# A change to a kernel

A Trainium2 kernel in Tile for eight cores. Each change is traced through the code before it is run; then its result is given, and at the end why.

## The inputs

From the reference program:

~~~python
kernel_name = 'mk_prb_d1_jaxref_r8_b8db9f'
~~~

The reference program's inputs, by name, type and shape, before any split over the cores:

~~~text
L0_attn_x: bfloat16 [4, 512, 256]
L0_attn_Wq: bfloat16 [256, 256]
L0_attn_Wk: bfloat16 [256, 16]
L0_attn_Wv: bfloat16 [256, 16]
L0_attn_Wo: bfloat16 [256, 256]
L0_attn_bo: bfloat16 [256]
L0_ffn_router_w: bfloat16 [256, 64]
L0_ffn_router_bias: bfloat16 [64]
L0_ffn_wg: bfloat16 [64, 256, 64]
L0_ffn_wu: bfloat16 [64, 256, 64]
L0_ffn_wd: bfloat16 [64, 64, 256]
L0_ffn_swg: bfloat16 [2, 256, 256]
L0_ffn_swu: bfloat16 [2, 256, 256]
L0_ffn_swd: bfloat16 [2, 256, 256]
~~~

## The kernel

This version passes the check below.

~~~python
import numpy as np
import ml_dtypes
import concourse.bass as bass
import concourse.tile as tile
from concourse import mybir
from concourse.libnrt import (
    PhysicalAddress,
    get_dma_mask_from_physical,
    logical_to_physical_core_id,
)
F32 = mybir.dt.float32
BF16 = mybir.dt.bfloat16
ALU = mybir.AluOpType
ACTF = mybir.ActivationFunctionType
AX = mybir.AxisListType
BF = ml_dtypes.bfloat16
def input_shard_spec():
    return {
        "L0_attn_x": (("core_a", "core_b"), None, None),
        "L0_attn_Wq": (None, "hbm"),
        "L0_attn_Wo": ("hbm", None),
        "L0_ffn_wg": ("hbm", None, None),
        "L0_ffn_wu": ("hbm", None, None),
        "L0_ffn_wd": ("hbm", None, None),
        "L0_ffn_swg": ("hbm", None, None),
        "L0_ffn_swu": ("hbm", None, None),
        "L0_ffn_swd": ("hbm", None, None),
    }
def _constants():
    ident = np.eye(128, dtype=np.float32)
    q = np.arange(128)[:, None] % 64
    sel = (np.arange(64)[None, :] > q).astype(np.float32)
    kk = np.arange(128)[:, None]
    j = np.arange(64)[None, :]
    mask_t = np.where((kk > j) & (kk <= j + 64), 3e38, 0.0)
    before = np.zeros((128, 64), np.float32)
    before[17::32] = -1e9
    packed = np.concatenate([ident, sel, mask_t, before], axis=1).astype(BF)
    inv = np.exp(-np.log(np.float32(10000.0)) * (np.arange(0, 8, 2, dtype=np.float32) / 8)).astype(np.float32)
    pos = np.arange(512, dtype=np.float32)
    th = (pos[:, None] * inv[None, :]).astype(np.float64)
    c, s = np.cos(th), np.sin(th)
    tab = np.concatenate([c, c, np.ones((512, 8)), -s, s], axis=1).astype(np.float32)
    tab = tab.reshape(4, 128, 24).transpose(1, 0, 2).copy()
    return packed, tab
def kernel(tc: tile.TileContext, ins: dict, outs: list) -> None:
    nc = tc.nc
    x, Wq, Wk, Wv, Wo, bo = (ins["L0_attn_" + n] for n in ("x", "Wq", "Wk", "Wv", "Wo", "bo"))
    rw, rb, wg, wu, wd, swg, swu, swd = (
        ins["L0_ffn_" + n]
        for n in ("router_w", "router_bias", "wg", "wu", "wd", "swg", "swu", "swd")
    )
    out = outs[0]
    packed_np, tab_np = _constants()
    packed_d = nc.inline_tensor(packed_np, name="packed_c")
    tab_d = nc.inline_tensor(tab_np, name="rope_c")
    with (
        tc.sbuf_pool(name="main", bufs=1) as mp,
        tc.sbuf_pool(name="ffn", bufs=3) as fp,
        tc.psum_pool(name="psf", bufs=4) as psf,
        tc.psum_pool(name="psa", bufs=4) as psa,
    ):
        def T(shape, dt, name):
            return mp.tile(shape, dt, name=name)
        xs = T([128, 4, 256], BF16, "xs")
        consts = T([128, 320], BF16, "consts")
        wqk = T([128, 2, 144], BF16, "wqk")
        def load_x(eng, h):
            eng.dma_start(
                xs[:, 2 * h : 2 * h + 2, :],
                x[0, h * 256 : h * 256 + 256].rearrange("(i p) d -> p i d", p=128),
            )
        load_x(nc.sync, 0)
        nc.scalar.dma_start(consts[:], packed_d[:])
        load_x(nc.sync, 1)
        nc.scalar.dma_start(wqk[:, :, 0:128], Wq.rearrange("(p k) c -> p k c", k=2))
        nc.gpsimd.dma_start(wqk[:, :, 128:144], Wk.rearrange("(p k) c -> p k c", k=2))
        tab = T([128, 4, 24], F32, "tab")
        nc.gpsimd.dma_start(tab[:], tab_d[:])
        ident = consts[:, 0:128]
        sel = consts[:, 128:192].bitcast(mybir.dt.uint16)
        maskt = consts[:, 192:256]
        before = consts[:, 256:320]
        wr = T([128, 2, 64], BF16, "wr")
        nc.sync.dma_start(wr[:], rw.rearrange("(p k) e -> p k e", k=2))
        wv = T([128, 2, 16], BF16, "wv")
        nc.sync.dma_start(wv[:], Wv.rearrange("(p k) c -> p k c", k=2))
        rbt = T([128, 64], BF16, "rbt")
        nc.sync.dma_start(rbt[:], rb[:].partition_broadcast(128))
        me = nc.sync.partition_id()
        mine = bass.ds((nc.vector.partition_id() % 2) * 32, 32)
        swg_s = T([128, 2, 256], BF16, "swg_s")
        swu_s = T([128, 2, 256], BF16, "swu_s")
        swd_s = T([128, 2, 256], BF16, "swd_s")
        wu_s = [T([128, 2, 16, 64], BF16, f"wu_s{a}") for a in range(2)]
        wg_s = [T([128, 2, 16, 64], BF16, f"wg_s{a}") for a in range(2)]
        wd_s = [T([128, 8, 256], BF16, f"wd_s{a}") for a in range(2)]
        wo_s = T([128, 256], BF16, "wo_s")
        bo_b = T([128, 256], BF16, "bo_b")
        nc.sync.dma_start(swu_s[:], swu[0].rearrange("(p k) h -> p k h", k=2))
        def load_up(dst, src, a):
            for k in range(2):
                nc.sync.dma_start(
                    dst[a][:, k, :, :],
                    src[a * 16 : a * 16 + 16].rearrange("e (p k) f -> k p e f", k=2)[k],
                )
        load_up(wu_s, wu, 0)
        load_up(wu_s, wu, 1)
        nc.sync.dma_start(bo_b[:], bo[:].partition_broadcast(128))
        nc.sync.dma_start(swg_s[:], swg[0].rearrange("(p k) h -> p k h", k=2))
        load_up(wg_s, wg, 0)
        load_up(wg_s, wg, 1)
        nc.sync.dma_start(wo_s[:], Wo[:, :])
        nc.sync.dma_start(swd_s[:], swd[0].rearrange("(s p) d -> p s d", p=128))
        for a in range(2):
            nc.sync.dma_start(
                wd_s[a][:],
                wd[a * 16 : a * 16 + 16].rearrange("e (fi t) d -> (e fi) t d", fi=8),
            )
        xnT = T([128, 2, 576], BF16, "xnT")
        qpad = T([128, 4, 8, 32], BF16, "qpad")
        kpad = T([128, 4, 4, 32], BF16, "kpad")
        mpad = T([128, 8, 4, 32], BF16, "mpad")
        kT = T([128, 576], BF16, "kT")
        vsb = T([128, 8, 20], BF16, "vsb")
        ones = T([128, 128], BF16, "ones")
        mhalf = T([128, 2], F32, "mhalf")
        warm = T([128, 2], F32, "warm")
        nc.gpsimd.memset(mhalf[:], -0.5)
        nc.scalar.activation(warm[:], mhalf[:], ACTF.Exp)
        nc.gpsimd.memset(ones[:], 1.0)
        nc.gpsimd.memset(xnT[:, :, 0:64], 0.0)
        nc.gpsimd.tensor_copy(kT[:, 0:64], before)
        nc.gpsimd.memset(vsb[:, :, 16:17], 1.0)
        zero = T([128, 512], BF16, "zero")
        nc.vector.memset(zero[:], 0.0)
        nc.vector.memset(mpad[:], 0.0)
        nc.vector.memset(qpad[:], 0.0)
        nc.vector.memset(qpad[:, :, :, 17:18], 1.0)
        nc.vector.memset(kpad[:], 0.0)
        ra = [T([128, 2, 9, 16], F32, f"ra{ip}") for ip in range(2)]
        rbm = [T([128, 2, 9, 16], F32, f"rbm{ip}") for ip in range(2)]
        for ip in range(2):
            nc.vector.memset(rbm[ip][:, :, :, 8:16], 0.0)
        nc.vector.memset(kpad[:, :, :, 16:17], 4.0)
        hot = psf.tile([128, 512], F32, name="hot", tag="f")
        for _ in range(5):
            nc.tensor.matmul(hot[:], zero[:, 0:128], zero[:], start=True, stop=True)
        st = T([128, 4, 6], F32, "st")
        mv = T([128, 4, 2], F32, "mv")
        rstd = T([128, 4], F32, "rstd")
        nmr = T([128, 4], F32, "nmr")
        vpe = T([128, 4], F32, "vpe")
        negm = T([128, 4], F32, "negm")
        xn = T([128, 4, 256], BF16, "xn")
        xT = T([128, 2, 512], BF16, "xT")
        plg = psa.tile([128, 448], F32, name="plg", tag="sc")
        pv = plg[:, 320:448].rearrange("p (b d) -> p b d", d=16)
        plg = plg[:, 0:320].rearrange("p (i e) -> p i e", e=64)
        wqc = T([128, 2, 144], BF16, "wqc")
        wq_h = wqc[:].rearrange("p k (h d) -> p k h d", d=16)
        tabr = T([128, 4, 24], F32, "tabr")
        cT = [T([128, 512], BF16, f"cT{a}") for a in range(2)]
        pqs_ = []
        def turn(src, dst, off, ip):
            pt = psf.tile([128, 2, 2, 128], BF16, name="ptx", tag="f")
            for ii in range(2):
                for k in range(2):
                    nc.tensor.transpose(
                        pt[:, k, ii, :],
                        src[:, ip * 2 + ii, :].rearrange("p (d k) -> p k d", k=2)[:, k, :],
                        ident,
                    )
            nc.scalar.copy(
                dst[:, :, off + ip * 256 : off + 256 + ip * 256], pt[:].rearrange("p k i t -> p k (i t)")
            )
        def proj(ip):
            pq = psa.tile([128, 2, 216], F32, name="pq", tag="sc")
            pqs_.append(pq)
            for ii in range(2):
                i = ip * 2 + ii
                for k in range(2):
                    xk = xT[:, k, i * 128 : 128 + i * 128]
                    nc.tensor.matmul(
                        pq[:, ii, 0:144], xk, wqc[:, k, :],
                        start=ii + k == 0, stop=k == 1, skip_group_check=True,
                    )
                    nc.tensor.matmul(
                        pq[:, ii, 144:216].rearrange("p (h s d) -> p h s d", s=2, d=4),
                        xk,
                        wq_h[:, k, :, 0:8].rearrange("p h (s d) -> p h s d", s=2)[:, :, ::-1, :],
                        start=False, stop=k == 1, skip_group_check=True,
                    )
            for i in (2 * ip, 2 * ip + 1):
                for k in range(2):
                    nc.tensor.matmul(
                        plg[:, i, :], xT[:, k, i * 128 : (i + 1) * 128], wr[:, k, :], start=k == 0, stop=k == 1
                    )
        def stats(h):
            hs = slice(2 * h, 2 * h + 2)
            for i in (2 * h, 2 * h + 1):
                nc.vector.bn_stats(st[:, i, :], xs[:, i, :])
            for i in (2 * h, 2 * h + 1):
                nc.vector.bn_aggr(mv[:, i, :], st[:, i, :])
            nc.vector.tensor_scalar(vpe[:, hs], mv[:, hs, 1], 1e-5, None, ALU.add)
            nc.gpsimd.tensor_tensor(rstd[:, hs], vpe[:, hs], mhalf[:], ALU.pow)
            nc.vector.tensor_scalar(negm[:, hs], mv[:, hs, 0], -1.0, None, ALU.mult)
            return nc.gpsimd.tensor_tensor(nmr[:, hs], negm[:, hs], rstd[:, hs], ALU.mult)
        def norm(i):
            nc.vector.tensor_scalar(
                xn[:, i, :], xs[:, i, :], mv[:, i, 0:1], rstd[:, i : i + 1], ALU.subtract, ALU.mult
            )
        def rope_scale(ip):
            il = slice(ip * 2, ip * 2 + 2)
            nc.vector.tensor_tensor(
                tabr[:, il, :], tab[:, il, :], rstd[:, il].unsqueeze(2).to_broadcast([128, 2, 24]), ALU.mult
            )
        def rope(ip):
            il = slice(ip * 2, ip * 2 + 2)
            pqa = pqs_[ip][:, :, 0:144].rearrange("p i (h d) -> p i h d", d=16)
            pqs = pqs_[ip][:, :, 144:216].rearrange("p i (h d) -> p i h d", d=8)
            nc.vector.tensor_tensor(
                ra[ip][:], pqa, tabr[:, il, 0:16].unsqueeze(2).to_broadcast([128, 2, 9, 16]), ALU.mult
            )
            nc.vector.tensor_tensor(
                rbm[ip][:, :, :, 0:8], pqs, tabr[:, il, 16:24].unsqueeze(2).to_broadcast([128, 2, 9, 8]), ALU.mult
            )
            nc.vector.tensor_tensor(
                kpad[:, il, :, 0:16],
                ra[ip][:, :, 8:9, :].to_broadcast([128, 2, 4, 16]),
                rbm[ip][:, :, 8:9, :].to_broadcast([128, 2, 4, 16]),
                ALU.add,
            )
            nc.vector.tensor_tensor(
                qpad[:, il, :, 0:16], ra[ip][:, :, 0:8, :], rbm[ip][:, :, 0:8, :], ALU.add
            )
        def lhs(ws, sh, t, k):
            if t < 2:
                return sh[:, k, t * 128 : (t + 1) * 128]
            a, tt = divmod(t - 2, 8)
            return ws[a][:, k, :, :].rearrange("p e (fi t) -> p (e fi) t", fi=8)[:, :, tt]
        uT = [T([128, 512], BF16, f"uT{t}") for t in range(18)]
        hT = [T([128, 512], BF16, f"hT{t}") for t in range(18)]
        def up(t, halves=(0, 1), pu=None):
            if pu is None:
                pu = psf.tile([128, 512], F32, name="pu", tag="f")
            for h in halves if t < 2 else (0,):
                cs = slice(h * 256, h * 256 + 256) if t < 2 else slice(0, 512)
                for k in range(2):
                    nc.tensor.matmul(
                        pu[:, cs], lhs(wu_s, swu_s, t, k), xnT[:, k, 64 + cs.start : 64 + cs.stop],
                        start=k == 0, stop=k == 1,
                    )
            return pu
        late = (9, 11, 13, 15, 17)
        def evac(t, pu):
            if t in late:
                nc.vector.tensor_tensor(uT[t][:], pu[:], cT[(t - 2) // 8][:], ALU.mult)
                return
            nc.scalar.copy(uT[t][:], pu[:])
            if t >= 2:
                nc.gpsimd.tensor_tensor(uT[t][:], uT[t][:], cT[(t - 2) // 8][:], ALU.mult)
        turn(xs, xT, 0, 0)
        turn(xs, xT, 0, 1)
        pcm = psa.tile([128, 144], F32, name="pcm", tag="sc")
        for k in range(2):
            nc.tensor.matmul(pcm[:], ones[:], wqk[:, k, :], start=k == 0, stop=k == 1)
        for k in range(2):
            nc.tensor.matmul(plg[:, 4, :], ones[:], wr[:, k, :], start=k == 0, stop=k == 1)
        with tc.manual_schedule(engines={mybir.EngineType.DVE, mybir.EngineType.Pool}):
            stats(0)
            pw = stats(1)
            norm(0)
            nc.scalar.activation(xn[:, 1, :], xs[:, 1, :], ACTF.Identity, bias=nmr[:, 1:2], scale=rstd[:, 1:2])
            turn(xn, xnT, 64, 0)
            nc.vector.scalar_tensor_tensor(
                wqc[:], pcm[:].unsqueeze(1).to_broadcast([128, 2, 144]), -1.0 / 256.0, wqk[:], ALU.mult, ALU.add
            )
            rope_scale(0)
            norm(2)
            norm(3)
            rope_scale(1)
            proj(0)
            rope(0)
            turn(xn, xnT, 64, 1)
            proj(1)
            rope(1)
            pus = [up(t, (0,)) for t in range(2)]
            for t in range(2):
                up(t, (1,), pus[t])
        lgs = T([128, 5, 64], F32, "lgs")
        nc.scalar.copy(lgs[:], plg)
        for b in range(8):
            for k in range(2):
                nc.tensor.matmul(
                    pv[:, b, :], xnT[:, k, b * 64 : b * 64 + 128], wv[:, k, :], start=k == 0, stop=k == 1
                )
        nc.scalar.copy(vsb[:, :, 0:16], pv)
        qT1 = [T([128, 4, 128], BF16, f"qT1{h}") for h in range(2)]
        qT2 = [T([128, 4, 128], BF16, f"qT2{h}") for h in range(2)]
        def qh(i, j):
            return qpad[:, i, 4 * j : 4 * j + 4, :].rearrange("p h d -> p (h d)")
        def turn_q(hf):
            pt = psa.tile([128, 6, 128], BF16, name="ptq", tag="sc")
            for ii in range(2):
                nc.tensor.transpose(
                    pt[:, 4 + ii, :], kpad[:, hf * 2 + ii, :, :].rearrange("p r d -> p (r d)"), ident
                )
            for ii in range(2):
                for j in range(2):
                    nc.tensor.transpose(
                        pt[:, 2 * ii : 2 * ii + 2, j * 64 : j * 64 + 64], qh(hf * 2 + ii, j), ident
                    )
            nc.scalar.mul(
                kT[:, 64 + hf * 256 : 320 + hf * 256], pt[:, 4:6, :].rearrange("p i t -> p (i t)"), 0.25
            )
            nc.scalar.copy(qT1[hf][:], pt[:, 0:4, :])
        turn_q(0)
        for t in range(2):
            evac(t, pus[t])
        turn_q(1)
        S4 = [128, 4, 64]
        lg = T(S4, F32, "lg")
        lb = T(S4, F32, "lb")
        m8 = T([128, 4, 8], F32, "m8")
        nlmax = T([128, 4], F32, "nlmax")
        ex = T(S4, F32, "ex")
        den = T([128, 4], F32, "den")
        cdup = T([128, 4, 2, 16, 8], BF16, "cdup")
        nc.gpsimd.tensor_tensor(
            lb[:], lgs[:, 4:5, :].to_broadcast(S4), nmr[:].unsqueeze(2).to_broadcast(S4), ALU.mult
        )
        nc.gpsimd.tensor_tensor(lg[:], lgs[:, 0:4, :], rstd[:].unsqueeze(2).to_broadcast(S4), ALU.mult)
        nc.gpsimd.tensor_tensor(lg[:], lg[:], lb[:], ALU.add)
        nc.gpsimd.tensor_tensor(lb[:], lg[:], rbt[:].unsqueeze(1).to_broadcast(S4), ALU.add)
        def router_top():
            nc.vector.tensor_reduce(nlmax[:], lg[:], axis=AX.X, op=ALU.max, negate=True)
            for i in range(4):
                nc.vector.max(m8[:, i, :], lb[:, i, :])
            for i in range(4):
                nc.scalar.activation(ex[:, i, :], lg[:, i, :], ACTF.Exp, bias=nlmax[:, i : i + 1])
        def router_weights():
            for i in range(4):
                nc.vector.scalar_tensor_tensor(
                    ex[:, i, :], lb[:, i, :], m8[:, i, 3:4], ex[:, i, :], ALU.is_ge, ALU.mult,
                    accum_out=den[:, i : i + 1],
                )
            nc.vector.reciprocal(den[:], den[:])
            for i in range(4):
                dst = cdup[:, i, :, :, :].rearrange("p a e f -> p (a e) f")
                src = ex[:, i, mine].unsqueeze(2).to_broadcast([128, 32, 8])
                nc.vector.tensor_scalar(dst, src, den[:, i : i + 1], None, ALU.mult)
        def router_transpose(a):
            pt = psa.tile([128, 512], BF16, name="ptc", tag="sc")
            for i in range(4):
                nc.tensor.transpose(
                    pt[:, i * 128 : (i + 1) * 128],
                    cdup[:, i, a, :, :].rearrange("p e f -> p (e f)"),
                    ident,
                )
            nc.scalar.copy(cT[a][:], pt[:])
        PT = [T([128, 4, 4, 128], BF16, f"PT{hf}") for hf in range(2)]
        asb = T([128, 8, 4, 16], BF16, "asb")
        aT = T([128, 512], BF16, "aT")
        def score_max(hf):
            for gp in (0, 2):
                ps = [psa.tile([128, 4, 128], F32, name="ps", tag="sc") for _ in range(2)]
                for bi in range(4):
                    b = hf * 4 + bi
                    for g in (gp, gp + 1):
                        nc.tensor.matmul(
                            ps[g - gp][:, bi, :],
                            qT1[hf][32 * g : 32 * g + 32, bi, :],
                            kT[32 * g : 32 * g + 32, b * 64 : b * 64 + 128],
                            start=True, stop=True,
                        )
                for g in (gp, gp + 1):
                    nc.vector.copy_predicated(
                        ps[g - gp][:, :, 64:128],
                        sel.unsqueeze(1).to_broadcast([128, 4, 64]),
                        ps[g - gp][:, :, 0:64],
                    )
                    nc.vector.tensor_reduce(
                        mpad[:, hf * 4 : hf * 4 + 4, g, 16], ps[g - gp][:, :, 64:128],
                        axis=AX.X, op=ALU.max, negate=True,
                    )
        def fold_max(hf):
            pt = psa.tile([128, 4, 2, 64], F32, name="ptm", tag="sc")
            for ii in range(2):
                for j in range(2):
                    nc.tensor.matmul(
                        pt[:, 2 * ii : 2 * ii + 2, j, :], qh(hf * 2 + ii, j), ident,
                        start=ii + j == 0, stop=False, skip_group_check=True,
                    )
            for bi in range(4):
                nc.tensor.matmul(
                    pt[:, bi, :, :],
                    mpad[:, hf * 4 + bi, :, :].rearrange("p g d -> p (g d)"),
                    ident, start=False, stop=True, skip_group_check=True,
                )
            nc.scalar.copy(qT2[hf][:], pt[:].rearrange("p b j q -> p b (j q)"))
        def probs(hf):
            for gp in (0, 2):
                ps = [psa.tile([128, 4, 128], F32, name="pst", tag="sc") for _ in range(2)]
                for bi in range(4):
                    b = hf * 4 + bi
                    for g in (gp, gp + 1):
                        nc.tensor.matmul(
                            ps[g - gp][:, bi, :],
                            kT[32 * g : 32 * g + 32, b * 64 : b * 64 + 128],
                            qT2[hf][32 * g : 32 * g + 32, bi, :],
                            start=True, stop=True,
                        )
                for g in (gp, gp + 1):
                    last = nc.scalar.activation(PT[hf][:, g, :, :], ps[g - gp][:], ACTF.Exp)
                pr = PT[hf][:, g - 1 : g + 1, :, :].rearrange("p g b (j q) -> p (g b j) q", j=2)
                nc.vector.tensor_tensor(
                    pr, pr, maskt.unsqueeze(1).to_broadcast([128, 16, 64]), ALU.min
                )
            return last
        def attend(hf):
            po = psa.tile([128, 4, 4, 17], F32, name="po", tag="sc")
            for bi in range(4):
                b = hf * 4 + bi
                for g in range(4):
                    nc.tensor.matmul(
                        po[:, bi, g, :], PT[hf][:, g, bi, :], vsb[:, b, 0:17], start=True, stop=True
                    )
            rec = T([128, 4, 4], F32, f"rec{hf}")
            nc.vector.reciprocal(rec[:], po[:, :, :, 16])
            nc.vector.tensor_tensor(
                asb[:, hf * 4 : hf * 4 + 4, :, :],
                po[:, :, :, 0:16],
                rec[:].unsqueeze(3).to_broadcast([128, 4, 4, 16]),
                ALU.mult,
            )
            pa = psa.tile([128, 4, 64], F32, name="pa", tag="sc")
            for bi in range(4):
                for j in range(2):
                    nc.tensor.matmul(
                        pa[64 * j : 64 * j + 64, bi, :],
                        asb[:, hf * 4 + bi, :, :].rearrange("p g d -> p (g d)"),
                        ident[:, 64 * j : 64 * j + 64],
                        start=True, stop=True,
                    )
            nc.scalar.copy(aT[:, hf * 256 : hf * 256 + 256], pa[:].rearrange("p b q -> p (b q)"))
        score_max(0)
        router_top()
        fold_max(0)
        score_max(1)
        router_weights()
        router_transpose(0)
        router_transpose(1)
        probs(0)
        fold_max(1)
        last_exp = probs(1)
        xh = T([128, 4, 256], F32, "xh")
        boh = T([128, 256], F32, "boh")
        recv = [T([128, 8, 256], BF16, f"recv{i}") for i in range(4)]
        with tc.issue_after(pw.ins):
            nc.gpsimd.tensor_scalar(boh[:], bo_b[:], 0.5, None, ALU.mult)
            for i in range(4):
                nc.gpsimd.tensor_scalar(xh[:, i, :], xs[:, i, :], 0.5, None, ALU.mult)
                nc.gpsimd.tensor_tensor(xh[:, i, :], xh[:, i, :], boh[:], ALU.add)
            for i in range(4):
                nc.gpsimd.memset(recv[i][:, :, :].bitcast(F32), 0.0)
        for t in range(2, 18):
            if t not in late:
                evac(t, up(t))
        outv = out.rearrange("c (i p) d -> i p c d", p=128)
        recv = [recv0[:] for recv0 in recv]
        pieces = [(0, 0, 256), (1, 0, 256), (2, 0, 256), (3, 0, 128), (3, 128, 256)]
        with tc.collective(
            replica_groups=[list(range(8))],
            shared_outs=recv,
            sems=5,
        ) as cc:
            pos = {}
            def down(n, t):
                i, lo, hi = pieces[n]
                if t == 0:
                    pos[n] = psa.tile([128, 256], F32, name=f"pout{n}", tag="sc")
                w = swd_s[:, t, lo:hi] if t < 2 else wd_s[(t - 2) // 8][:, (t - 2) % 8, lo:hi]
                nc.tensor.matmul(
                    pos[n][:, lo:hi], hT[t][:, i * 128 : i * 128 + 128], w, start=t == 0, stop=False
                )
            def project(n):
                i, lo, hi = pieces[n]
                nc.tensor.matmul(
                    pos[n][:, lo:hi], aT[:, i * 128 : i * 128 + 128], wo_s[:, lo:hi], start=False, stop=True
                )
                nc.vector.tensor_tensor(recv[i][:, 0, lo:hi], pos[n][:, lo:hi], xh[:, i, lo:hi], ALU.add)
            def exchange(first, ns):
                for arm in tc.SwitchCoreId([mybir.EngineType.Pool], n=128):
                    rank = arm.logical % 8
                    if rank == 0:
                        if first:
                            cc.wait_entry_barrier(synchronizes=[recv[3][:, 1:8, :]])
                        inc = 0
                        for r in range(1, 8):
                            src = logical_to_physical_core_id(arm.logical + r, arm.node_id_4)
                            inc += bin(get_dma_mask_from_physical(src, arm.pa.phys)).count("1")
                        for n in ns:
                            i, lo, hi = pieces[n]
                            cc.wait_inc(cc.sems[n], inc, acquire=[recv[i][:, 1:8, lo:hi]])
                    else:
                        dst = logical_to_physical_core_id(arm.logical - rank, arm.node_id_4)
                        pa = PhysicalAddress.from_phys(dst, node_id=arm.node_id_4)
                        for n in ns:
                            i, lo, hi = pieces[n]
                            cc.remote_dma(
                                recv[i][:, rank, lo:hi],
                                recv[i][:, 0, lo:hi],
                                remote_sem=cc.sems[n],
                                pid=pa.pnc,
                                routing_id=pa.rid,
                                dma_engine_mask=get_dma_mask_from_physical(arm.pa.phys, dst),
                            )
            def finish(n):
                i, lo, hi = pieces[n]
                fin = T([128, 4, hi - lo], BF16, f"fin{n}")
                r2 = recv[i].rearrange("p (c s) d -> p c s d", s=2)
                nc.vector.tensor_tensor(fin[:], r2[:, :, 0, lo:hi], r2[:, :, 1, lo:hi], ALU.add)
                with tc.If(me == 0):
                    nc.sync.dma_start(outv[i][:, :, lo:hi], fin[:])
            with tc.issue_after(last_exp.ins):
                for t in range(18):
                    pg = psf.tile([128, 512], F32, name="pg", tag="f")
                    for k in range(2):
                        nc.tensor.matmul(
                            pg[:], lhs(wg_s, swg_s, t, k), xnT[:, k, 64:576], start=k == 0, stop=k == 1
                        )
                    sg = fp.tile([128, 512], BF16, name="sg", tag="sg")
                    nc.scalar.activation(sg[:], pg[:], ACTF.Silu)
                    nc.vector.tensor_tensor(hT[t][:], sg[:], uT[t][:], ALU.mult)
                    if t in (1, 3):
                        attend(t // 2)
                    if t + 5 in late:
                        evac(t + 5, up(t + 5))
                    if t >= 2:
                        down(0, t - 2)
            down(0, 16)
            down(0, 17)
            with tc.manual_schedule(engines={mybir.EngineType.DVE, mybir.EngineType.Pool}):
                for n in range(5):
                    if n:
                        for t in range(18):
                            down(n, t)
                    project(n)
                    if n == 1:
                        exchange(True, (0, 1))
                    if n == 2:
                        finish(0)
                    if n == 3:
                        finish(1)
                exchange(False, (2, 3, 4))
                for n in (2, 3, 4):
                    finish(n)
~~~

## The check

Each version is built for the chip and then run in the instruction-level simulator with its race detector on. The run must end, and the outputs must be finite and agree with the reference within bounds. A version can fail by a data race, a semaphore race, a deadlock, NaN or inf, wrong values, a read of memory that it has not written, or a refusal by the build. The simulator fills memory that was never written with NaN and refuses most reads of bytes that still belong to an earlier tile. Tile gives a tile its slot at its first write; tiles of one tag take their slots in the order in which the code first writes them, while other ready work may be reordered; a deadlock over slots is found when the kernel is built. The race detector takes semaphore waits and drains, with what follows from them, as order. Queue order serves between TensorE's matmuls and transposes, except in the row-tile case below; on another engine it does not order a compute instruction's write after an earlier compute instruction's read, whatever the distance. It also counts as data races, when nothing orders them, two engines on one PSUM bank and 32-partition quadrant, reads included; two matmuls from different row tiles of one tiling mode into one bank and quadrant; and two Pool instructions in which different Q7 cores both read or both write the same 16 partitions, the cores being counted from each operand's start partition. A wait on an engine's compute instruction covers its earlier compute instructions. Most reads of SBUF or PSUM bytes last written under another tensor's name are refused, padding included.

## Change 1, to the kernel above

~~~diff
--- before.py
+++ after.py
@@ -1,3 +1,4 @@
+from contextlib import ExitStack
 import numpy as np
 import ml_dtypes
 import concourse.bass as bass
@@ -55,6 +56,7 @@
     packed_d = nc.inline_tensor(packed_np, name="packed_c")
     tab_d = nc.inline_tensor(tab_np, name="rope_c")
     with (
+        ExitStack() as ctx,
         tc.sbuf_pool(name="main", bufs=1) as mp,
         tc.sbuf_pool(name="ffn", bufs=3) as fp,
         tc.psum_pool(name="psf", bufs=4) as psf,
@@ -62,6 +64,11 @@
     ):
         def T(shape, dt, name):
             return mp.tile(shape, dt, name=name)
+        E = mybir.EngineType
+        ctx.enter_context(tc.manual_schedule(engines={E.PE, E.Activation, E.DVE, E.Pool}))
+        mine = bass.ds((nc.vector.partition_id() % 2) * 32, 32)
+        zero = T([128, 128], BF16, "zero")
+        nc.gpsimd.memset(zero[:], 0.0)
         xs = T([128, 4, 256], BF16, "xs")
         consts = T([128, 320], BF16, "consts")
         wqk = T([128, 2, 144], BF16, "wqk")
@@ -88,7 +95,6 @@
         rbt = T([128, 64], BF16, "rbt")
         nc.sync.dma_start(rbt[:], rb[:].partition_broadcast(128))
         me = nc.sync.partition_id()
-        mine = bass.ds((nc.vector.partition_id() % 2) * 32, 32)
         swg_s = T([128, 2, 256], BF16, "swg_s")
         swu_s = T([128, 2, 256], BF16, "swu_s")
         swd_s = T([128, 2, 256], BF16, "swd_s")
@@ -126,26 +132,26 @@
         ones = T([128, 128], BF16, "ones")
         mhalf = T([128, 2], F32, "mhalf")
         warm = T([128, 2], F32, "warm")
+        ra = [T([128, 2, 9, 16], F32, f"ra{ip}") for ip in range(2)]
+        rbm = [T([128, 2, 9, 16], F32, f"rbm{ip}") for ip in range(2)]
         nc.gpsimd.memset(mhalf[:], -0.5)
         nc.scalar.activation(warm[:], mhalf[:], ACTF.Exp)
         nc.gpsimd.memset(ones[:], 1.0)
         nc.gpsimd.memset(xnT[:, :, 0:64], 0.0)
+        nc.gpsimd.memset(vsb[:, :, 16:17], 1.0)
+        nc.gpsimd.memset(qpad[:].bitcast(F32), 0.0)
+        nc.gpsimd.memset(qpad[:, :, :, 17:18], 1.0)
+        for ip in range(2):
+            nc.gpsimd.memset(rbm[ip][:, :, :, 8:16], 0.0)
         nc.gpsimd.tensor_copy(kT[:, 0:64], before)
-        nc.gpsimd.memset(vsb[:, :, 16:17], 1.0)
-        zero = T([128, 512], BF16, "zero")
-        nc.vector.memset(zero[:], 0.0)
         nc.vector.memset(mpad[:], 0.0)
-        nc.vector.memset(qpad[:], 0.0)
-        nc.vector.memset(qpad[:, :, :, 17:18], 1.0)
         nc.vector.memset(kpad[:], 0.0)
-        ra = [T([128, 2, 9, 16], F32, f"ra{ip}") for ip in range(2)]
-        rbm = [T([128, 2, 9, 16], F32, f"rbm{ip}") for ip in range(2)]
-        for ip in range(2):
-            nc.vector.memset(rbm[ip][:, :, :, 8:16], 0.0)
         nc.vector.memset(kpad[:, :, :, 16:17], 4.0)
-        hot = psf.tile([128, 512], F32, name="hot", tag="f")
+        hot = psf.tile([128, 4, 128], F32, name="hot", tag="f")
         for _ in range(5):
-            nc.tensor.matmul(hot[:], zero[:, 0:128], zero[:], start=True, stop=True)
+            nc.tensor.matmul(
+                hot[:], zero[:], zero[:].unsqueeze(1).to_broadcast([128, 4, 128]), start=True, stop=True
+            )
         st = T([128, 4, 6], F32, "st")
         mv = T([128, 4, 2], F32, "mv")
         rstd = T([128, 4], F32, "rstd")
@@ -154,6 +160,7 @@
         negm = T([128, 4], F32, "negm")
         xn = T([128, 4, 256], BF16, "xn")
         xT = T([128, 2, 512], BF16, "xT")
+        pcm = psa.tile([128, 144], F32, name="pcm", tag="sc")
         plg = psa.tile([128, 448], F32, name="plg", tag="sc")
         pv = plg[:, 320:448].rearrange("p (b d) -> p b d", d=16)
         plg = plg[:, 0:320].rearrange("p (i e) -> p i e", e=64)
@@ -191,11 +198,6 @@
                         wq_h[:, k, :, 0:8].rearrange("p h (s d) -> p h s d", s=2)[:, :, ::-1, :],
                         start=False, stop=k == 1, skip_group_check=True,
                     )
-            for i in (2 * ip, 2 * ip + 1):
-                for k in range(2):
-                    nc.tensor.matmul(
-                        plg[:, i, :], xT[:, k, i * 128 : (i + 1) * 128], wr[:, k, :], start=k == 0, stop=k == 1
-                    )
         def stats(h):
             hs = slice(2 * h, 2 * h + 2)
             for i in (2 * h, 2 * h + 1):
@@ -252,56 +254,52 @@
                         start=k == 0, stop=k == 1,
                     )
             return pu
-        late = (9, 11, 13, 15, 17)
+        late = (7, 9, 11, 13, 15, 16, 17)
         def evac(t, pu):
             if t in late:
                 nc.vector.tensor_tensor(uT[t][:], pu[:], cT[(t - 2) // 8][:], ALU.mult)
                 return
             nc.scalar.copy(uT[t][:], pu[:])
-            if t >= 2:
-                nc.gpsimd.tensor_tensor(uT[t][:], uT[t][:], cT[(t - 2) // 8][:], ALU.mult)
+        def weigh(t):
+            nc.gpsimd.tensor_tensor(uT[t][:], uT[t][:], cT[(t - 2) // 8][:], ALU.mult)
         turn(xs, xT, 0, 0)
+        stats(0)
         turn(xs, xT, 0, 1)
-        pcm = psa.tile([128, 144], F32, name="pcm", tag="sc")
         for k in range(2):
             nc.tensor.matmul(pcm[:], ones[:], wqk[:, k, :], start=k == 0, stop=k == 1)
         for k in range(2):
             nc.tensor.matmul(plg[:, 4, :], ones[:], wr[:, k, :], start=k == 0, stop=k == 1)
-        with tc.manual_schedule(engines={mybir.EngineType.DVE, mybir.EngineType.Pool}):
-            stats(0)
-            pw = stats(1)
-            norm(0)
-            nc.scalar.activation(xn[:, 1, :], xs[:, 1, :], ACTF.Identity, bias=nmr[:, 1:2], scale=rstd[:, 1:2])
-            turn(xn, xnT, 64, 0)
-            nc.vector.scalar_tensor_tensor(
-                wqc[:], pcm[:].unsqueeze(1).to_broadcast([128, 2, 144]), -1.0 / 256.0, wqk[:], ALU.mult, ALU.add
-            )
-            rope_scale(0)
-            norm(2)
-            norm(3)
-            rope_scale(1)
-            proj(0)
-            rope(0)
-            turn(xn, xnT, 64, 1)
-            proj(1)
-            rope(1)
-            pus = [up(t, (0,)) for t in range(2)]
-            for t in range(2):
-                up(t, (1,), pus[t])
+        for i in range(4):
+            for k in range(2):
+                nc.tensor.matmul(
+                    plg[:, i, :], xT[:, k, i * 128 : (i + 1) * 128], wr[:, k, :], start=k == 0, stop=k == 1
+                )
+        stats(1)
+        norm(0)
+        nc.scalar.activation(xn[:, 1, :], xs[:, 1, :], ACTF.Identity, bias=nmr[:, 1:2], scale=rstd[:, 1:2])
         lgs = T([128, 5, 64], F32, "lgs")
         nc.scalar.copy(lgs[:], plg)
-        for b in range(8):
-            for k in range(2):
-                nc.tensor.matmul(
-                    pv[:, b, :], xnT[:, k, b * 64 : b * 64 + 128], wv[:, k, :], start=k == 0, stop=k == 1
-                )
-        nc.scalar.copy(vsb[:, :, 0:16], pv)
+        turn(xn, xnT, 64, 0)
+        nc.vector.scalar_tensor_tensor(
+            wqc[:], pcm[:].unsqueeze(1).to_broadcast([128, 2, 144]), -1.0 / 256.0, wqk[:], ALU.mult, ALU.add
+        )
+        rope_scale(0)
+        norm(2)
+        norm(3)
+        rope_scale(1)
+        proj(0)
+        turn(xn, xnT, 64, 1)
+        proj(1)
+        rope(0)
+        rope(1)
+        pus = [up(t, (0,)) for t in range(2)]
         qT1 = [T([128, 4, 128], BF16, f"qT1{h}") for h in range(2)]
         qT2 = [T([128, 4, 128], BF16, f"qT2{h}") for h in range(2)]
         def qh(i, j):
             return qpad[:, i, 4 * j : 4 * j + 4, :].rearrange("p h d -> p (h d)")
         def turn_q(hf):
-            pt = psa.tile([128, 6, 128], BF16, name="ptq", tag="sc")
+            pool, tag = ((psa, "sc"), (psf, "f"))[hf]
+            pt = pool.tile([128, 6, 128], BF16, name="ptq", tag=tag)
             for ii in range(2):
                 nc.tensor.transpose(
                     pt[:, 4 + ii, :], kpad[:, hf * 2 + ii, :, :].rearrange("p r d -> p (r d)"), ident
@@ -315,10 +313,6 @@
                 kT[:, 64 + hf * 256 : 320 + hf * 256], pt[:, 4:6, :].rearrange("p i t -> p (i t)"), 0.25
             )
             nc.scalar.copy(qT1[hf][:], pt[:, 0:4, :])
-        turn_q(0)
-        for t in range(2):
-            evac(t, pus[t])
-        turn_q(1)
         S4 = [128, 4, 64]
         lg = T(S4, F32, "lg")
         lb = T(S4, F32, "lb")
@@ -333,12 +327,14 @@
         nc.gpsimd.tensor_tensor(lg[:], lgs[:, 0:4, :], rstd[:].unsqueeze(2).to_broadcast(S4), ALU.mult)
         nc.gpsimd.tensor_tensor(lg[:], lg[:], lb[:], ALU.add)
         nc.gpsimd.tensor_tensor(lb[:], lg[:], rbt[:].unsqueeze(1).to_broadcast(S4), ALU.add)
+        def router_max():
+            nc.vector.tensor_reduce(nlmax[:], lg[:], axis=AX.X, op=ALU.max, negate=True)
+        def router_exp():
+            for i in range(4):
+                nc.scalar.activation(ex[:, i, :], lg[:, i, :], ACTF.Exp, bias=nlmax[:, i : i + 1])
         def router_top():
-            nc.vector.tensor_reduce(nlmax[:], lg[:], axis=AX.X, op=ALU.max, negate=True)
             for i in range(4):
                 nc.vector.max(m8[:, i, :], lb[:, i, :])
-            for i in range(4):
-                nc.scalar.activation(ex[:, i, :], lg[:, i, :], ACTF.Exp, bias=nlmax[:, i : i + 1])
         def router_weights():
             for i in range(4):
                 nc.vector.scalar_tensor_tensor(
@@ -351,7 +347,7 @@
                 src = ex[:, i, mine].unsqueeze(2).to_broadcast([128, 32, 8])
                 nc.vector.tensor_scalar(dst, src, den[:, i : i + 1], None, ALU.mult)
         def router_transpose(a):
-            pt = psa.tile([128, 512], BF16, name="ptc", tag="sc")
+            pt = psf.tile([128, 512], BF16, name="ptc", tag="f")
             for i in range(4):
                 nc.tensor.transpose(
                     pt[:, i * 128 : (i + 1) * 128],
@@ -362,30 +358,29 @@
         PT = [T([128, 4, 4, 128], BF16, f"PT{hf}") for hf in range(2)]
         asb = T([128, 8, 4, 16], BF16, "asb")
         aT = T([128, 512], BF16, "aT")
-        def score_max(hf):
-            for gp in (0, 2):
-                ps = [psa.tile([128, 4, 128], F32, name="ps", tag="sc") for _ in range(2)]
-                for bi in range(4):
-                    b = hf * 4 + bi
-                    for g in (gp, gp + 1):
-                        nc.tensor.matmul(
-                            ps[g - gp][:, bi, :],
-                            qT1[hf][32 * g : 32 * g + 32, bi, :],
-                            kT[32 * g : 32 * g + 32, b * 64 : b * 64 + 128],
-                            start=True, stop=True,
-                        )
+        def score_max(hf, gp):
+            ps = [psa.tile([128, 4, 128], F32, name="ps", tag="sc") for _ in range(2)]
+            for bi in range(4):
+                b = hf * 4 + bi
                 for g in (gp, gp + 1):
-                    nc.vector.copy_predicated(
-                        ps[g - gp][:, :, 64:128],
-                        sel.unsqueeze(1).to_broadcast([128, 4, 64]),
-                        ps[g - gp][:, :, 0:64],
-                    )
-                    nc.vector.tensor_reduce(
-                        mpad[:, hf * 4 : hf * 4 + 4, g, 16], ps[g - gp][:, :, 64:128],
-                        axis=AX.X, op=ALU.max, negate=True,
-                    )
+                    nc.tensor.matmul(
+                        ps[g - gp][:, bi, :],
+                        qT1[hf][32 * g : 32 * g + 32, bi, :],
+                        kT[32 * g : 32 * g + 32, b * 64 : b * 64 + 128],
+                        start=True, stop=True,
+                    )
+            for g in (gp, gp + 1):
+                nc.vector.copy_predicated(
+                    ps[g - gp][:, :, 64:128],
+                    sel.unsqueeze(1).to_broadcast([128, 4, 64]),
+                    ps[g - gp][:, :, 0:64],
+                )
+                nc.vector.tensor_reduce(
+                    mpad[:, hf * 4 : hf * 4 + 4, g, 16], ps[g - gp][:, :, 64:128],
+                    axis=AX.X, op=ALU.max, negate=True,
+                )
         def fold_max(hf):
-            pt = psa.tile([128, 4, 2, 64], F32, name="ptm", tag="sc")
+            pt = psf.tile([128, 4, 2, 64], F32, name="ptm", tag="f")
             for ii in range(2):
                 for j in range(2):
                     nc.tensor.matmul(
@@ -399,33 +394,36 @@
                     ident, start=False, stop=True, skip_group_check=True,
                 )
             nc.scalar.copy(qT2[hf][:], pt[:].rearrange("p b j q -> p b (j q)"))
-        def probs(hf):
-            for gp in (0, 2):
-                ps = [psa.tile([128, 4, 128], F32, name="pst", tag="sc") for _ in range(2)]
-                for bi in range(4):
-                    b = hf * 4 + bi
-                    for g in (gp, gp + 1):
-                        nc.tensor.matmul(
-                            ps[g - gp][:, bi, :],
-                            kT[32 * g : 32 * g + 32, b * 64 : b * 64 + 128],
-                            qT2[hf][32 * g : 32 * g + 32, bi, :],
-                            start=True, stop=True,
-                        )
+        def probs(hf, gp):
+            ps = [psa.tile([128, 4, 128], F32, name="pst", tag="sc") for _ in range(2)]
+            for bi in range(4):
+                b = hf * 4 + bi
                 for g in (gp, gp + 1):
-                    last = nc.scalar.activation(PT[hf][:, g, :, :], ps[g - gp][:], ACTF.Exp)
-                pr = PT[hf][:, g - 1 : g + 1, :, :].rearrange("p g b (j q) -> p (g b j) q", j=2)
-                nc.vector.tensor_tensor(
-                    pr, pr, maskt.unsqueeze(1).to_broadcast([128, 16, 64]), ALU.min
-                )
+                    nc.tensor.matmul(
+                        ps[g - gp][:, bi, :],
+                        kT[32 * g : 32 * g + 32, b * 64 : b * 64 + 128],
+                        qT2[hf][32 * g : 32 * g + 32, bi, :],
+                        start=True, stop=True,
+                    )
+            for g in (gp, gp + 1):
+                last = nc.scalar.activation(PT[hf][:, g, :, :], ps[g - gp][:], ACTF.Exp)
             return last
+        def window(hf, gp):
+            pr = PT[hf][:, gp : gp + 2, :, :].rearrange("p g b (j q) -> p (g b j) q", j=2)
+            nc.vector.tensor_tensor(
+                pr, pr, maskt.unsqueeze(1).to_broadcast([128, 16, 64]), ALU.min
+            )
+        po_ = [None, None]
         def attend(hf):
-            po = psa.tile([128, 4, 4, 17], F32, name="po", tag="sc")
+            po = po_[hf] = psa.tile([128, 4, 4, 17], F32, name="po", tag="sc")
             for bi in range(4):
                 b = hf * 4 + bi
                 for g in range(4):
                     nc.tensor.matmul(
                         po[:, bi, g, :], PT[hf][:, g, bi, :], vsb[:, b, 0:17], start=True, stop=True
                     )
+        def attend_norm(hf):
+            po = po_[hf]
             rec = T([128, 4, 4], F32, f"rec{hf}")
             nc.vector.reciprocal(rec[:], po[:, :, :, 16])
             nc.vector.tensor_tensor(
@@ -434,6 +432,7 @@
                 rec[:].unsqueeze(3).to_broadcast([128, 4, 4, 16]),
                 ALU.mult,
             )
+        def attend_turn(hf):
             pa = psa.tile([128, 4, 64], F32, name="pa", tag="sc")
             for bi in range(4):
                 for j in range(2):
@@ -444,29 +443,66 @@
                         start=True, stop=True,
                     )
             nc.scalar.copy(aT[:, hf * 256 : hf * 256 + 256], pa[:].rearrange("p b q -> p (b q)"))
-        score_max(0)
+        pool_work = T([128, 4, 256], F32, "xh")
+        xh = pool_work
+        boh = T([128, 256], F32, "boh")
+        recv = [T([128, 8, 256], BF16, f"recv{i}") for i in range(4)]
+        def residual(i):
+            nc.gpsimd.tensor_scalar(xh[:, i, :], xs[:, i, :], 0.5, None, ALU.mult)
+            nc.gpsimd.tensor_tensor(xh[:, i, :], xh[:, i, :], boh[:], ALU.add)
+        for i in range(4):
+            nc.gpsimd.memset(recv[i][:, :, :].bitcast(F32), 0.0)
+        nc.gpsimd.tensor_scalar(boh[:], bo_b[:], 0.5, None, ALU.mult)
+        residual(0)
+        residual(1)
+        turn_q(0)
+        for t in range(2):
+            up(t, (1,), pus[t])
+        for b in range(8):
+            for k in range(2):
+                nc.tensor.matmul(
+                    pv[:, b, :], xnT[:, k, b * 64 : b * 64 + 128], wv[:, k, :], start=k == 0, stop=k == 1
+                )
+        nc.scalar.copy(vsb[:, :, 0:16], pv)
+        evac(0, pus[0])
+        evac(1, pus[1])
+        router_max()
+        score_max(0, 0)
+        turn_q(1)
+        router_exp()
+        score_max(0, 2)
         router_top()
+        def ups(*ts):
+            for t in ts:
+                evac(t, up(t))
+        ups(2, 3, 4)
         fold_max(0)
-        score_max(1)
+        ups(5)
+        probs(0, 0)
         router_weights()
+        ups(6)
+        probs(0, 2)
+        score_max(1, 0)
         router_transpose(0)
         router_transpose(1)
-        probs(0)
+        score_max(1, 2)
+        for t in range(2, 7):
+            weigh(t)
+        ups(8, 10, 12)
+        window(0, 0)
+        window(0, 2)
         fold_max(1)
-        last_exp = probs(1)
-        xh = T([128, 4, 256], F32, "xh")
-        boh = T([128, 256], F32, "boh")
-        recv = [T([128, 8, 256], BF16, f"recv{i}") for i in range(4)]
-        with tc.issue_after(pw.ins):
-            nc.gpsimd.tensor_scalar(boh[:], bo_b[:], 0.5, None, ALU.mult)
-            for i in range(4):
-                nc.gpsimd.tensor_scalar(xh[:, i, :], xs[:, i, :], 0.5, None, ALU.mult)
-                nc.gpsimd.tensor_tensor(xh[:, i, :], xh[:, i, :], boh[:], ALU.add)
-            for i in range(4):
-                nc.gpsimd.memset(recv[i][:, :, :].bitcast(F32), 0.0)
-        for t in range(2, 18):
-            if t not in late:
-                evac(t, up(t))
+        ups(14)
+        probs(1, 0)
+        probs(1, 2)
+        attend(0)
+        attend_norm(0)
+        for t in (8, 10, 12, 14):
+            weigh(t)
+        residual(2)
+        residual(3)
+        window(1, 0)
+        window(1, 2)
         outv = out.rearrange("c (i p) d -> i p c d", p=128)
         recv = [recv0[:] for recv0 in recv]
         pieces = [(0, 0, 256), (1, 0, 256), (2, 0, 256), (3, 0, 128), (3, 128, 256)]
@@ -523,36 +559,51 @@
                 nc.vector.tensor_tensor(fin[:], r2[:, :, 0, lo:hi], r2[:, :, 1, lo:hi], ALU.add)
                 with tc.If(me == 0):
                     nc.sync.dma_start(outv[i][:, :, lo:hi], fin[:])
-            with tc.issue_after(last_exp.ins):
-                for t in range(18):
-                    pg = psf.tile([128, 512], F32, name="pg", tag="f")
-                    for k in range(2):
-                        nc.tensor.matmul(
-                            pg[:], lhs(wg_s, swg_s, t, k), xnT[:, k, 64:576], start=k == 0, stop=k == 1
-                        )
-                    sg = fp.tile([128, 512], BF16, name="sg", tag="sg")
-                    nc.scalar.activation(sg[:], pg[:], ACTF.Silu)
-                    nc.vector.tensor_tensor(hT[t][:], sg[:], uT[t][:], ALU.mult)
-                    if t in (1, 3):
-                        attend(t // 2)
-                    if t + 5 in late:
-                        evac(t + 5, up(t + 5))
-                    if t >= 2:
-                        down(0, t - 2)
-            down(0, 16)
-            down(0, 17)
-            with tc.manual_schedule(engines={mybir.EngineType.DVE, mybir.EngineType.Pool}):
-                for n in range(5):
-                    if n:
-                        for t in range(18):
-                            down(n, t)
-                    project(n)
-                    if n == 1:
-                        exchange(True, (0, 1))
-                    if n == 2:
-                        finish(0)
-                    if n == 3:
-                        finish(1)
-                exchange(False, (2, 3, 4))
-                for n in (2, 3, 4):
-                    finish(n)
+            pgs = {}
+            def gate(t):
+                pgs[t] = psf.tile([128, 512], F32, name="pg", tag="f")
+                for k in range(2):
+                    nc.tensor.matmul(
+                        pgs[t][:], lhs(wg_s, swg_s, t, k), xnT[:, k, 64:576], start=k == 0, stop=k == 1
+                    )
+            def hidden(t):
+                sg = fp.tile([128, 512], BF16, name="sg", tag="sg")
+                nc.scalar.activation(sg[:], pgs[t][:], ACTF.Silu)
+                nc.vector.tensor_tensor(hT[t][:], sg[:], uT[t][:], ALU.mult)
+            extra = {4: 7, 6: 9, 8: 11, 10: 13, 12: 15, 13: 16, 14: 17}
+            for t in range(22):
+                if t < 18:
+                    gate(t)
+                if t == 3:
+                    attend_turn(0)
+                if t == 4:
+                    attend(1)
+                    attend_norm(1)
+                if t in extra:
+                    evac(extra[t], up(extra[t]))
+                if t == 5:
+                    attend_turn(1)
+                if t >= 3 and t - 3 < 18:
+                    hidden(t - 3)
+                if t >= 5 and t < 18:
+                    down(0, t - 5)
+            for t in range(13):
+                down(1, t)
+            for t in range(13, 18):
+                down(0, t)
+            for t in range(13, 18):
+                down(1, t)
+            for n in range(5):
+                if n > 1:
+                    for t in range(18):
+                        down(n, t)
+                project(n)
+                if n == 1:
+                    exchange(True, (0, 1))
+                if n == 2:
+                    finish(0)
+                if n == 3:
+                    finish(1)
+            exchange(False, (2, 3, 4))
+            for n in (2, 3, 4):
+                finish(n)
~~~

### Trace

1. Hunks in order.
 - An `ExitStack` holds `manual_schedule` over PE, Activation, DVE and Pool for the whole body. `mine` moves up. `zero` shrinks to [128,128] and is set on Pool.
 - The memsets of `qpad`, `rbm` and `vsb` column 16 go to Pool. `hot` becomes [128,4,128].
 - `pcm` comes before `plg` in tag "sc". The router matmuls leave `proj`.
 - `late` becomes (7,9,11,13,15,16,17), and `weigh` is split from `evac`.
 - `ptq` for half 1, `ptc` and `ptm` move to tag "f".
 - `score_max`, `probs` and `attend` are split. `recv` memsets, `boh`, `residual(0)` and `residual(1)` move up.
 - The gate loop is pipelined: `gate(t)`, `hidden(t-3)`, `down(0,t-5)`. Pieces 0 and 1 interleave. The `issue_after` blocks go.

2. Do the operands stay legal? `qpad[:].bitcast(F32)` has an innermost run of 32 bf16, giving 16 words, and zero has the same bits. `hot` is 4*128*4 = 2048 bytes, one bank. Its moving operand has 512 columns with a zero step, and a source may repeat. All new Pool work touches SBUF only. `weigh` works on `uT` and `cT`, both SBUF. These are legal.

3. Who writes first? `zero` is set before `hot` is multiplied. `qpad` is zeroed, then column 17 is set, and `rope` writes 0:16. `rbm` columns 8:16 are set on Pool and 0:8 by `rope` on DVE before the adds. `kT[:, 0:64]` comes from `before`, and `turn_q` writes 64:320 and 320:576. Score block b=3 reads 192:320, inside the first half, so `score_max(0,0)` may precede `turn_q(1)`. Block b=7 reads 448:576, after `turn_q(1)`. `lgs` reads `plg` columns 0:320: slice 4 and slices 0 to 3 are all multiplied before it. Every byte has a writer.

4. Does the shared bank of `plg` and `pv` lose sums? Each group closes before the next start, and a start clears bits, not data. `pv` follows the `lgs` copy, and same-bank accesses of two engines within one tensor are serialized. The two halves of `pus` are likewise separate groups, the first being complete when the second starts. `pos[0]` and `pos[1]` interleave, but they are separate tiles in separate banks. No sum is lost.

5. Tag "sc", four slots, PE order: `pcm`, `plg`, `pq0`, `pq1`. `ptq` of half 0 takes the slot of `pcm`, released by the `wqc` instruction, which DVE issues before either `rope`. `score_max(0,0)` needs two slots, and `rope(0)` and `rope(1)` free both `pq`. `score_max(0,2)` needs two more: `ptq` is freed by the `qT1` copy and `plg` by the `vsb` copy, both earlier on ACT. `probs(0,0)` and `probs(0,2)` take the slots of the two score pairs. `score_max(1,0)` waits for the Exp of `probs(0,0)`, whose ACT predecessors include evacs of earlier `up` calls and the `qT2` copy of `fold_max(0)`, all earlier in the code. `score_max(1,2)` waits for the Exp of `probs(0,2)`. `probs(1,*)` waits for DVE reduces that precede `window(0,*)`. `po` and `pa` follow the Exps. No wait points forward.

6. Tag "f" before the gates: `hot`, four `ptx`, and two `pus`, where the fifth to seventh reuse `hot` and the first two `ptx`. `ptq` of half 1 can use the slot of a `ptx` already copied. `pu2`, `pu3`, `pu4`, `ptm`, `pu5`, `pu6` are each evacuated by ACT in the same order. `ptc` needs `cdup` from `router_weights`. DVE runs that before `score_max(1,0)`, and its `ex` comes from `router_exp`, early on ACT. This closes.

7. Gate loop, first trips. Gates 0 to 3 fill four slots. At t=3 `hidden(0)` is issued, and `gate(4)` waits for its Silu. At t=4 `pgs` 1,2,3,4 are live and `up(7)` comes in code before `hidden(1)`. Can that deadlock? `up(7)` waits for Silu 1. On ACT, Silu 1 follows Silu 0, because `evac(7)` is on DVE. It reads `pgs[1]`, already written, and writes the second of three `sg` slots. It needs nothing from `up(7)`. Engine streams are separate, so PE resumes.

8. Middle and last trips. At t=6 `up(9)` waits for Silu 3, which needs the `sg` of Silu 0, freed by DVE multiply 0. That multiply precedes `attend_norm(1)` and `evac(7)` on DVE. In general, `up` at trip t needs Silu t-3, which needs multiply t-6. It was issued at trip t-3, behind only DVE work already issued. At t=12 `up(15)` waits for Silu 9 and multiply 6. At t=13 `gate(13)` can use the slot of `pu15` after DVE evacuates it, and `up(16)` needs Silu 10 and multiply 7. At t=14 `up(17)` needs Silu 11 and multiply 8. Had the late evac been on ACT, a cycle would close, but 7, 9, 11, 13, 15, 16 and 17 are all in `late`.

9. Is each `uT` ready and weighted once? `ups` cover 2,3,4,5,6,8,10,12,14. `weigh` covers 2 to 6, then 8,10,12,14. The `late` ones multiply in `evac`. `hidden(7)` comes at t=10, after `evac(7)` at t=4; `hidden(16)` comes at t=19 and `hidden(17)` at t=20, after their evacs at 13 and 14. `down(0,t-5)` covers 0 to 12 with `hT` issued two trips before. Then `down(0,13..17)` follows, and piece 1 takes 0 to 12 and 13 to 17. Each has one start at t=0 and a stop in `project`.

10. Attention. `window(0,*)` precedes `attend(0)`, and `window(1,*)` precedes `attend(1)` at t=4. Slice `gp : gp + 2` equals the old `g - 1 : g + 1` at g = gp+1. DVE runs `attend_norm(0)`, both windows, multiply 0, then `attend_norm(1)`. PE reaches `attend(1)` after `gate(4)`, which needs only Silu 0. Both halves of `aT` precede `project(0)`. Row tiles: each `ps` bank gets one g, and a reused bank is first read out by ACT or DVE, so no two row tiles meet in it.

11. The exchange. `recv` memsets run 0 to 3 on Pool before the collective. The entry barrier names `recv[3]`, the last one memset, and `shared_outs=recv` names all four. `residual` lies before the exchange and writes `xh`, read by `project`. Removing `issue_after(pw.ins)` leaves Pool in code order, with the router logits ahead of this work. `finish(0)` waits for sends that need only pieces 0 and 1, both projected. The semaphores and increments are unchanged. Nothing circular appears.

12. `mine` is computed earlier on the same engine that uses it. The manual schedule closes after the pools; no printed line makes that order matter.

13. Weighing: the riskiest access is the first write of `up(7)` with all four "f" slots held. The Silu of `hidden(1)` closes it, since it depends on neither PE's later work nor a full `sg` tag. No fault was found. The remaining doubt is the builder's handling of a body-wide manual order. The forecast is a pass.

Verdict before the run: it passes the check (chance of passing: 82 in 100).

### Result

The version passed the check.

## Why change 1 passed

A near version read memory that it had not written, or went out of bounds:

~~~text
concourse.bass_interp.WorkerFailure: Worker process crashed during simulation: 1 (exit code 1), 2 (exit code 1), 3 (exit code 1), 4 (exit code 1), 5 (exit code 1), 6 (exit code 1), 7 (exit code 1), 8 (exit code 1)
Worker 1 raised RuntimeError: Attempt to read data for sbuf tensor cT0_200 (id: 48) accessed memory that's uninitialized
(The other workers' errors are in this exception's `raised`, and on stderr.)
~~~

From that version to this one:

~~~diff
--- before.py
+++ after.py
@@ -261,6 +261,6 @@
                 return
             nc.scalar.copy(uT[t][:], pu[:])
-            if t >= 2:
-                nc.gpsimd.tensor_tensor(uT[t][:], uT[t][:], cT[(t - 2) // 8][:], ALU.mult)
+        def weigh(t):
+            nc.gpsimd.tensor_tensor(uT[t][:], uT[t][:], cT[(t - 2) // 8][:], ALU.mult)
         turn(xs, xT, 0, 0)
         stats(0)
@@ -487,4 +487,6 @@
         router_transpose(1)
         score_max(1, 2)
+        for t in range(2, 7):
+            weigh(t)
         ups(8, 10, 12)
         window(0, 0)
@@ -496,4 +498,6 @@
         attend(0)
         attend_norm(0)
+        for t in (8, 10, 12, 14):
+            weigh(t)
         residual(2)
         residual(3)
~~~

The easiest place to break is the read of `cT`. `ups(2, 3, 4)`, `ups(5)` and `ups(6)` now stand before `router_transpose(0)`, whose `nc.scalar.copy(cT[a][:], pt[:])` is the first write of `cT[0]`. For t = 2 to 6 the index `(t - 2) // 8` is 0.

`evac` for these t now only copies `pu` into `uT[t]`. The multiply sits in `weigh(t)`, and `for t in range(2, 7):` runs after both router transposes. The other readers, `weigh` of 8, 10, 12 and 14 and the `late` evacs, also come later in the code.

The near version kept the `nc.gpsimd.tensor_tensor` with `cT` inside `evac`. Its multiplies for 2 to 6 were therefore issued ahead of any write, and the message names `cT0_200` as uninitialized. The likely first reader is t = 2; the message does not name the instruction.

The deciding rule follows from the code and the message: a dependency is traced from an earlier write, so a read placed before the write gets no wait for it. In the kernel before the change, all `evac(t, up(t))` for t from 2 came after the transposes. On a chip the near version would likely weigh by stale bytes (not run).

The trace in hindsight. The forecast was right. Step 9 came nearest: it lists "`weigh` covers 2 to 6, then 8,10,12,14" but never sets these reads against the write of `cT`. Step 3, "Every byte has a writer", does not list `cT` either, so the main risk was passed over, though both statements hold.

Steps 7 and 8 recount correctly: `up(7)` needs Silu 1, `up(9)` Silu 3 and multiply 0, `up(15)` Silu 9 and multiply 6, `up(17)` Silu 11 and multiply 8. One clause of step 1 is false, without effect on the forecast: the memset of `vsb` column 16 does not go to Pool, since `nc.gpsimd.memset(vsb[:, :, 16:17], 1.0)` already stood there before the change and only moves up. The result settles the slot order of tag "f" and the doubt in steps 12 and 13 about a body-wide manual schedule, as far as build and simulator go.

To carry over. When producer calls are hoisted above the code that computes a factor, list every operand their helper reads and check that each one's first write still stands earlier in the code, as for `cT` inside `evac`.
